# A change to a kernel

A Trainium2 kernel in raw Bass. Each change is traced through the code before it is run; then its result is given, and at the end why.

## The reference

~~~python
import numpy as np
import jax
import jax.numpy as jnp
def _softmax(x, axis=-1):
    return jax.nn.softmax(x, axis=axis)
def _gelu(x):
    return jax.nn.gelu(x, approximate=True)
def _silu(x):
    return jax.nn.silu(x)
def _sigmoid(x):
    return jax.nn.sigmoid(x)
def _layernorm(x, axis=-1, eps=1e-05):
    m = jnp.mean(x, axis=axis, keepdims=True)
    v = jnp.var(x, axis=axis, keepdims=True)
    return (x - m) / jnp.sqrt(v + eps)
def _scatter_add(tgt, idx, src, axis=0):
    return tgt.at[idx].add(src)
def _segment_sum(src, seg, n):
    return jax.ops.segment_sum(src, seg, n)
kernel_name = 'mk_prb_d1_jaxref_r4_d96c4e'
def setup_inputs(seed: int=0):
    np.random.seed(seed)
    _w = jnp.asarray
    def _L0_attn_setup():
        import jax, jax.numpy as jnp
        import numpy as np
        D_MODEL = 256
        B, S = (4, 1024)
        def _linear_scan(x_scan, a):
            def combine(l, r):
                al, xl = l
                ar, xr = r
                return (al * ar, ar * xl + xr)
            _, h = jax.lax.associative_scan(combine, (a, x_scan), axis=1)
            return h
        key = jax.random.key(seed)
        ks = jax.random.split(key, 4)
        scale = 1.0 / np.sqrt(D_MODEL)
        return {'x': jax.random.normal(ks[0], (B, S, D_MODEL), dtype=jnp.float32), 'Wg': jax.random.normal(ks[1], (D_MODEL, D_MODEL), dtype=jnp.float32) * scale, 'bg': jnp.zeros((D_MODEL,), dtype=jnp.float32), 'Wv': jax.random.normal(ks[2], (D_MODEL, D_MODEL), dtype=jnp.float32) * scale, 'bv': jnp.zeros((D_MODEL,), dtype=jnp.float32), 'Wd': jax.random.normal(ks[3], (D_MODEL, D_MODEL), dtype=jnp.float32) * scale, 'bd': jnp.ones((D_MODEL,), dtype=jnp.float32)}
    _L0_attn_in = _L0_attn_setup()
    def _L0_ffn_setup():
        import jax, jax.numpy as jnp
        import numpy as np
        B, S, D, E, TOP_K = (2, 256, 256, 8, 2)
        H = 4 * D
        key = jax.random.key(seed)
        ks = jax.random.split(key, 12)
        sc = 0.02
        return {'x': jax.random.normal(ks[0], (B, S, D), jnp.float32), 'Wg': jax.random.normal(ks[1], (E, D), jnp.float32) * sc, 'bg': jnp.zeros((E,), jnp.float32), 'bias': jnp.zeros((E,), jnp.float32), 'W1': jax.random.normal(ks[2], (E, H, D), jnp.float32) * sc, 'b1': jnp.zeros((E, H), jnp.float32), 'W2': jax.random.normal(ks[3], (E, D, H), jnp.float32) * sc, 'b2': jnp.zeros((E, D), jnp.float32), 'Ws1': jax.random.normal(ks[4], (H, D), jnp.float32) * sc, 'bs1': jnp.zeros((H,), jnp.float32), 'Ws2': jax.random.normal(ks[5], (D, H), jnp.float32) * sc, 'bs2': jnp.zeros((D,), jnp.float32)}
    _L0_ffn_in = _L0_ffn_setup()
    _d = {'L0_attn_x': _L0_attn_in['x'], 'L0_attn_Wg': _L0_attn_in['Wg'], 'L0_attn_bg': _L0_attn_in['bg'], 'L0_attn_Wv': _L0_attn_in['Wv'], 'L0_attn_bv': _L0_attn_in['bv'], 'L0_attn_Wd': _L0_attn_in['Wd'], 'L0_attn_bd': _L0_attn_in['bd'], 'L0_ffn_Wg': _L0_ffn_in['Wg'], 'L0_ffn_bg': _L0_ffn_in['bg'], 'L0_ffn_bias': _L0_ffn_in['bias'], 'L0_ffn_W1': _L0_ffn_in['W1'], 'L0_ffn_b1': _L0_ffn_in['b1'], 'L0_ffn_W2': _L0_ffn_in['W2'], 'L0_ffn_b2': _L0_ffn_in['b2'], 'L0_ffn_Ws1': _L0_ffn_in['Ws1'], 'L0_ffn_bs1': _L0_ffn_in['bs1'], 'L0_ffn_Ws2': _L0_ffn_in['Ws2'], 'L0_ffn_bs2': _L0_ffn_in['bs2']}
    _x0 = _d['L0_attn_x']
    _d['L0_attn_x'] = jax.random.normal(jax.random.fold_in(jax.random.key(seed), 1), (8, 512, 256), dtype=_x0.dtype)
    del _x0
    return _d
def reference(L0_attn_x, L0_attn_Wg, L0_attn_bg, L0_attn_Wv, L0_attn_bv, L0_attn_Wd, L0_attn_bd, L0_ffn_Wg, L0_ffn_bg, L0_ffn_bias, L0_ffn_W1, L0_ffn_b1, L0_ffn_W2, L0_ffn_b2, L0_ffn_Ws1, L0_ffn_bs1, L0_ffn_Ws2, L0_ffn_bs2):
    def _L0_attn_ref(x, Wg, bg, Wv, bv, Wd, bd):
        import jax, jax.numpy as jnp
        import numpy as np
        D_MODEL = 256
        B, S = (4, 1024)
        def _linear_scan(x_scan, a):
            def combine(l, r):
                al, xl = l
                ar, xr = r
                return (al * ar, ar * xl + xr)
            _, h = jax.lax.associative_scan(combine, (a, x_scan), axis=1)
            return h
        g = jnp.einsum('bsd,de->bse', x, Wg) + bg
        v = jnp.einsum('bsd,de->bse', x, Wv) + bv
        d = jnp.einsum('bsd,de->bse', x, Wd) + bd
        x_scan = jax.nn.sigmoid(g) * jnp.tanh(v)
        a = 0.001 + 0.998 * jax.nn.sigmoid(d)
        return _linear_scan(x_scan, a)
    def _L0_ffn_ref(x, Wg, bg, bias, W1, b1, W2, b2, Ws1, bs1, Ws2, bs2):
        import jax, jax.numpy as jnp
        import numpy as np
        B, S, D, E, TOP_K = (2, 256, 256, 8, 2)
        H = 4 * D
        b, s, d = x.shape
        xf = x.reshape(-1, d)
        T = xf.shape[0]
        scores = jax.nn.sigmoid(xf @ Wg.T + bg + bias)
        top_scores, top_idx = jax.lax.top_k(scores, TOP_K)
        weights = jnp.zeros((T, E), scores.dtype)
        weights = weights.at[jnp.arange(T)[:, None], top_idx].add(top_scores)
        h = jax.nn.gelu(jnp.einsum('td,ehd->teh', xf, W1) + b1, approximate=False)
        eo = jnp.einsum('teh,edh->ted', h, W2) + b2
        combined = jnp.einsum('ted,te->td', eo, weights)
        shared = jax.nn.gelu(xf @ Ws1.T + bs1, approximate=False) @ Ws2.T + bs2
        return (shared + combined).reshape(b, s, d)
    x = L0_attn_x
    xn = _layernorm(x, axis=-1)
    x = x + _L0_attn_ref(xn, L0_attn_Wg, L0_attn_bg, L0_attn_Wv, L0_attn_bv, L0_attn_Wd, L0_attn_bd) + _L0_ffn_ref(xn, L0_ffn_Wg, L0_ffn_bg, L0_ffn_bias, L0_ffn_W1, L0_ffn_b1, L0_ffn_W2, L0_ffn_b2, L0_ffn_Ws1, L0_ffn_bs1, L0_ffn_Ws2, L0_ffn_bs2)
    return x
_drawn_inputs = setup_inputs
def setup_inputs(seed=0):
    import zlib
    import numpy as np
    out = dict(_drawn_inputs(seed))
    spreads = {'L0_attn_bg': (0.0, 0.471),
     'L0_attn_bv': (0.0, 0.1),
     'L0_attn_bd': (1.0, 0.2),
     'L0_ffn_bg': (0.0, 0.1),
     'L0_ffn_bias': (0.0, 0.1),
     'L0_ffn_b1': (0.0, 0.31),
     'L0_ffn_b2': (0.0, 0.1),
     'L0_ffn_bs1': (0.0, 0.268),
     'L0_ffn_bs2': (0.0, 0.1)}
    factors = {}
    for name, (base, spread) in spreads.items():
        noise = np.random.default_rng([zlib.crc32(name.encode()), seed]).standard_normal(out[name].shape)
        drawn = base * np.exp(spread * noise) if base else spread * noise
        out[name] = jnp.asarray(drawn.astype(out[name].dtype))
    for name, factor in factors.items():
        out[name] = (out[name] * factor).astype(out[name].dtype)
    return out
~~~

## The kernel

This version passes the check below. Parts that the changes do not touch are left out, as marked.

~~~python
from contextlib import ExitStack, contextmanager
import concourse.bass as bass
from concourse import mybir
F32, F16, I32, U32 = mybir.dt.float32, mybir.dt.float16, mybir.dt.int32, mybir.dt.uint32
ALU, ACT, AX = mybir.AluOpType, mybir.ActivationFunctionType, mybir.AxisListType
P = 128
SEQS, SEQ, D, H, E = 8, 512, 256, 1024, 8
TOKENS = SEQS * SEQ
TPB = SEQ // P
KD, KH = D // P, H // P
ROWS, MID, LOW = 256, 128, 64
NA, NB, NC = 28, 8, 7
SLOTS = NA + NB + NC
FIRST = NA // 2
SIZES = (ROWS,) * FIRST + (MID,) + (ROWS, LOW, ROWS, MID) * (NC - 1) + (ROWS, ROWS, LOW, MID)
DEEP = 4
LIST = E * TOKENS + 4 * ROWS
NW = E + 1
HALF = KD * H
WSET = 4 * HALF
GATES = 3 * D
GCOL = GATES + E
# ... lines 23 to 28 left out
RING = 4
# ... lines 30 to 36 left out
COLUMN = {ROWS: 0, MID: NA, LOW: NA + NB}
assert [SIZES.count(r) for r in (ROWS, MID, LOW)] == [NA, NB, NC]
PER = 45
NPAR = 12
# ... lines 41 to 46 stand in the diff
        self.got, self.added = got, added
        self.column = kth + COLUMN[rows]
        self.u, self.units = c % 2, UNITS[rows]
        self.tiles, self.parts = max(rows // P, 1), min(rows, P)
def ahead(n, c):
    return Slot(n, c, ROWS, n, n * KH, (n - c % DEEP) * 8 + 32, (n - c % 2) * 16 + 32)
def order(n):
    if not 0 <= n < SLOTS:
        return None
    past = SIZES[:n]
    dmas = [16 * max(r // P, 1) for r in SIZES[:n + 1]]
    return Slot(n, n, SIZES[n], past.count(SIZES[n]), sum(UNITS[r] for r in past), sum(dmas[n % DEEP::DEEP]),
                sum(dmas[n % 2::2]))
# ... lines 60 to 62 left out
    return next((order(n) for n in range(s.n - 1, -1, -1) if shares(order(n)) == shares(s)), None)
class Tally:
    def __init__(self, eng, sem):
        self.eng, self.sem, self.base, self.k = eng, sem, 0, 0
# ... lines 67 to 72 left out
    def loop(self, trips, per):
        start = self.k
        assert not self.base
        with self.eng.Fori(0, trips) as i:
            self.base, self.k = i * per + start, 0
            yield i
            assert self.k == per, self.k
        self.base, self.k = 0, start + trips * per
def layer(nc, x, w1, w2, gates, b1, b2, gbias, sbias, out):
    ctx = ExitStack()
    with ctx:
        def sb(name, shape, dt):
            return ctx.enter_context(nc.sbuf_tensor(name, shape, dt))
        def sem(name):
            return ctx.enter_context(nc.semaphore(name))
        xhl_dram = nc.dram_tensor("xhl_rows", (TOKENS + ROWS, 2 * D), F16, kind="Internal").ap()
        list_dram = nc.dram_tensor("lists", (LIST, 2), U32, kind="Internal").ap()
        W = sb("W", [P, NW * WSET], F16)
# ... lines 91 to 93 left out
        stage = [sb(f"stage{i}", [P, HALF], F32) for i in range(2)]
        rows = [sb(f"rows{i}", [P, 4 * SEQ], F16) for i in range(2)]
        arena = sb("arena", [P, 7680], F32)
# ... lines 97 to 101 left out
        before = sb("before", [P, P], F16)
        ones = sb("ones", [P, P], F16)
        onesf = sb("onesf", [P, P], F32)
# ... lines 105 to 132 left out
        late = arena[:, 7168 + KD * LOW:7168 + KD * LOW + 256]
        factors = [small[:, 200 + 2 * i:202 + 2 * i] for i in range(2)]
        yT = arena[:, 7168:7168 + KD * LOW]
        last = (NW - 1) * WSET
        gw_flat = W[:, last:last + 2 * KD * GCOL].rearrange("p (s n) -> p s n", s=2)
        gw = W[:, last:last + 2 * KD * GCOL].rearrange("p (s c n) -> p s c n", s=2, c=KD)
        at = last + 2 * KD * GCOL
# ... lines 140 to 148 stand in the diff
        ssq, total, bound, root = small[:, 234:238], small[:, 48:50], small[:, 50:51], small[:, 52:54]
        pw, scl = small[:, 56:59], small[:, 64:66]
# ... lines 151 to 154 left out
        count = small[:, 124:132]
        count_i, pad_i = small[:, 132:140].bitcast(I32), small[:, 140:148].bitcast(I32)
        pad, pad_end, room = small[:, 148:156], small[:, 156:164], small[:, 164:172]
        twos_i, twos = rt[:, 472:480].bitcast(I32), rt[:, 480:488]
        item_at, item_at_i = rt[:, 488:488 + TAIL], rt[:, 504:504 + TAIL].bitcast(I32)
        ones_e, lows_e, mid_end, low_end = onesf[:, 0:8], onesf[:, 8:16], onesf[:, 16:25], onesf[:, 25:33]
        step_mid, step_low, both, room_low = onesf[:, 33:42], onesf[:, 42:50], onesf[:, 50:58], onesf[:, 58:66]
        ones_i, lows_i = onesf[:, 66:74].bitcast(I32), onesf[:, 74:82].bitcast(I32)
        item_sets, item_addr, item_used = (late[:, 193 + i * TAIL:193 + (i + 1) * TAIL] for i in range(3))
        scratch = small[:, 172:173]
        carry, ebase = small[:, 176:184], small[:, 184:192]
        one = small[:, 192:200]
        top_z = small[:, 200:208].rearrange("p (k t) -> p k t", k=2)
# ... lines 168 to 192 left out
        ps_low16 = [ps_e[i][:, :].bitcast(F16) for i in (3, 1)]
# ... lines 194 to 200 stand in the diff
        spare_ok = sem("spare_ok")
        spare_out = sem("spare_out")
        stage_used = [[sem(f"stage_used{l}{part}") for part in range(2)] for l in range(2)]
        gw_ok = sem("gw_ok")
        ssq_ok, norm_ok, scale_ok, whi_ok = sem("ssq_ok"), sem("norm_ok"), sem("scale_ok"), sem("whi_ok")
        var_ok, rs_ok, xs_ok, xhi_ok, xhl_ok = (sem(n) for n in ("var_ok", "rs_ok", "xs_ok", "xhi_ok", "xhl_ok"))
        b1_ok, iota_ok, bias_half = sem("b1_ok"), sem("iota_ok"), sem("bias_half")
        xhl_out = sem("xhl_out")
        xT_ps, xT_ok = sem("xT_ps"), sem("xT_ok")
        logit_ps, top_ok, tanh_ok, mask_ok, rank_ps = (
            sem(n) for n in ("logit_ps", "top_ok", "tanh_ok", "mask_ok", "rank_ps"))
        place_ok, entry_ok = sem("place_ok"), sem("entry_ok")
        list_out = [sem(f"list_out{i}") for i in range(2)]
        ev_ps, ev_act = sem("ev_ps"), sem("ev_act")
        hhl_ok, y_ps, y_ok = sem("hhl_ok"), sem("y_ps"), sem("y_ok")
        dec_ok = sem("dec_ok")
        scan_ok, scanT_ps, r_ok = sem("scan_ok"), sem("scanT_ps"), sem("r_ok")
        o_out = sem("o_out")
        route_ok = sem("route_ok")
        rows_list_in = [sem(f"rows_list_in{i}") for i in range(DEEP)]
        adds_list_in = [sem(f"adds_list_in{i}") for i in range(DEEP)]
        b2_in = [sem(f"b2_in{i}") for i in range(DEEP)]
        rows_in = [sem(f"rows_in{i}") for i in range(DEEP)]
        low_w1_in, low_w2_in, mid_w1_in = (sem(n) for n in ("low_w1_in", "low_w2_in", "mid_w1_in"))
        yT_ok, yT_ps, add_ok = sem("yT_ok"), sem("yT_ps"), sem("add_ok")
        rowsT_ps, rowsT_ok = sem("rowsT_ps"), sem("rowsT_ok")
        par_in = [sem(f"par_in{i}") for i in range(DEEP)]
        add_out = [sem(f"add_out{i}") for i in range(2)]
        dve_own, pool_own = sem("dve_own"), sem("pool_own")
# ... lines 230 to 233 left out
        w1_v = w1.rearrange("e (c p) h -> e p c h", p=P)
        w2_v = w2.rearrange("e (j p) d -> e p j d", p=P)
        def chunks(ap, n):
            return ap.rearrange("p (t n) -> p t n", t=n)
        @block.sync
        def _(sp):
            def load_x(b):
# ... lines 241 to 249 stand in the diff
                for part in range(2):
                    load_w(l, part, 0)
            sp.dma_start(PT[:, :, 4:NPAR], b1).then_inc(tab_in, 16)
            sp.dma_start(gb, gbias[0].partition_broadcast(P)).then_inc(tab_in, 16)
            sp.dma_start(gb2, gbias[1].partition_broadcast(P)).then_inc(tab_in, 16)
# ... lines 255 to 263 stand in the diff
            sp.dma_start(list_v[P:LIST // ROWS], spare[0:LIST // ROWS - P]).then_inc(spare_out, 16)
            sp.dma_start(xhl_dram[TOKENS:].rearrange("(p t) d -> p (t d)", t=2),
                         zeros.bitcast(F16)).then_inc(spare_out, 16)
            sp.dma_start(out[TOKENS:].rearrange("(p t) d -> p (t d)", t=2), zeros).then_inc(spare_out, 16)
# ... lines 268 to 270 left out
            def store_base(b):
# ... lines 272 to 293 stand in the diff
                    for u in range(2):
# ... lines 295 to 303 left out
                    def set_values(s):
                        w = set_of(s)
                        sp.dma_start(par[s.c][:, :].unsqueeze(1), PT[:, bass.ds(w, 1), :]).then_inc(par_in[s.c], 16)
                        sp.dma_start(b2rows[s.c][:, :].unsqueeze(1), b2[bass.ds(w, 1), :].partition_broadcast(
                            P)).then_inc(b2_in[s.c], 16)
                    for n in range(DEEP):
                        load_list(order(n), slot_rows, rows_list_in, None if n else first_at)
# ... lines 311 to 317 stand in the diff
                sp.wait_ge(rows_in[s.c], s.got)
                load_list(s4, slot_rows, rows_list_in)
            def values_of(s, s2):
                if s.n < 2:
# ... lines 322 to 327 stand in the diff
                    sp.wait_ge(add_out[s.u], s.added - 16 * s.tiles)
                load_list(s2, slot_adds, adds_list_in)
            def low_weights(s, l, used):
                if s.kth == 0:
                    for part in range(2):
                        sp.wait_ge(stage_used[l][part], NW)
                else:
                    sp.wait_ge(y_ps, used.unit + used.units + H_A + RING)
                sp.dma_start((low_w1, low_w2)[l], W[:, bass.ds(set_of(s) * WSET + l * 2 * HALF, 2 * HALF)]).then_inc(
                    (low_w1_in, low_w2_in)[l], 16)
            def mid_weights(s, used):
# ... lines 339 to 342 left out
                sp.dma_start(mid_w1, W[:, bass.ds(set_of(s) * WSET, 2 * HALF)]).then_inc(mid_w1_in, 16)
            small = [order(n) for n in range(SLOTS) if SIZES[n] < ROWS]
            lows, mids = ([s for s in small if s.rows == r] for r in (LOW, MID))
            for n in range(SLOTS):
# ... lines 347 to 362 left out
                for k in range(1, NB):
                    if n == mids[k - 1].n + 1:
# ... lines 365 to 370 stand in the diff
        @block.gpsimd
        def _(pool):
            own = Tally(pool, pool_own)
            def made(ins):
# ... lines 375 to 377 left out
            pool.memset(onesf[:, :], 2.0).then_inc(const_ok, 1)
# ... lines 379 to 453 left out
            def scatter_add(s):
                if s.n:
                    pool.wait_ge(add_out[1 - s.u], order(s.n - 1).added)
# ... lines 457 to 468 left out
            for n in range(SLOTS):
# ... lines 470 to 473 left out
                scatter_add(order(n))
        @block.scalar
# ... lines 476 to 491 stand in the diff
            def high_part(n, l, part):
                if (l, part) == (0, 0):
# ... lines 494 to 500 stand in the diff
                act.wait_ge(xs_ok, b)
                A(xhl[:, :, 0:D], chunks(xs, TPB), ACT.Copy).then_inc(xhi_ok, 1)
            def x_T(b, u, i):
                act.wait_ge(xT_ps, b * 2 + i + 1)
                A(xT[u][:, 2 * i:2 * i + 2, :], chunks(ps_t16, 2), ACT.Copy).then_inc(xT_ok, 1)
            def score(b):
                act.wait_ge(top_ok, b + 1)
                A(top_t, small[:, 200:208], ACT.Tanh, scale=0.5).then_inc(tanh_ok, 1)
# ... lines 509 to 517 left out
            def gelu_wide(b, u, i):
                act.wait_ge(ev_ps, b * EVENTS + PROJ + i + 1)
                act.wait_ge(hhl_ok, b * KH + i + 1 + RING - WIDE)
                A(h32w[i % WIDE], ps_e[(2 * u + PROJ + i) % RING][:, :], ACT.Gelu, bias=PT[:, 0, 4 + i:5 + i],
                  scale=PT[:, 0, 0:1]).then_inc(ev_act, 1)
            def gelu(s, i, first=False):
# ... lines 524 to 527 left out
                for jj in range(e):
                    c = slice(jj * r, (jj + 1) * r)
                    ins = A(h32[k][:, c], ps_e[k][:, c], ACT.Gelu, bias=p[:, 4 + e * i + jj:5 + e * i + jj],
# ... lines 531 to 538 left out
            def normed(b, u):
                act.wait_ge(rs_ok, b + 1)
                act.wait_ge(xhl_ok, b)
                for t in range(TPB):
                    ins = A(xs[:, t * D:(t + 1) * D], xt[u][:, t * D:(t + 1) * D], ACT.Identity, bias=shift[:, t:t + 1],
                            scale=rs[:, t:t + 1])
                ins.then_inc(xs_ok, 1)
            def opening():
# ... lines 547 to 557 left out
                act.wait_ge(set_ok, 1)
                gelu_wide(0, 0, 0)
                high_part(0, 1, 1)
# ... lines 561 to 583 stand in the diff
                    if i in (2, 5):
                        decay(b, i // 3)
# ... lines 586 to 609 stand in the diff
                    for i in range(2):
# ... lines 611 to 617 left out
            A(ssq[:, 2:4], graw[:, 0:2], ACT.Square).then_inc(ssq_ok, 1)
# ... lines 619 to 622 left out
            act.wait_ge(scale_ok, 1)
            A(gw[:, 0, :, 0:D], chunks(graw, KD)[:, :, 0:D], ACT.Copy, scale=scl[:, 0:1]).then_inc(ghi_half, 1)
            x_T(0, 0, 0)
            A(gw[:, 0, :, D:GCOL], chunks(graw, KD)[:, :, D:GCOL], ACT.Copy, scale=scl[:, 0:1]).then_inc(whi_ok, 1)
            for part in range(4):
                squares(0, part // 2, part % 2)
            act.wait_ge(bias_half, 1)
            opening()
            with act.Fori(0, SEQS // 2 - 1) as it:
# ... lines 632 to 641 stand in the diff
                    rows_T(turn2)
            def small_slot(s, turn2=None):
                act.wait_ge(par_in[s.c], (s.n - s.c) * 4 + 16)
                for k in range(s.units):
                    gelu(s, k)
# ... lines 647 to 655 stand in the diff
        @block.vector
        def _(dve):
# ... lines 658 to 662 left out
            def scales(n):
                dve.wait_ge(norm_ok, 1 if n is None else n + 2)
                sums = ps_y[0][:, 0:4] if n is None or isinstance(n, int) and n == 0 else ps_l[:, 128:132]
                if isinstance(n, int) and n == 0:
                    own.mark(V.tensor_scalar(b1red, ps_y[0][:, 8:8 + NW], 0.5, None, ALU.mult))
                root_i, pw_i, scl_i = root.bitcast(I32), pw[:, 2:3].bitcast(I32), scl.bitcast(I32)
                seq(V.tensor_reduce(total, sums.rearrange("p (l q) -> p l q", q=2), AX.X, ALU.add))
                seq(V.tensor_scalar(total.bitcast(I32), total.bitcast(I32), SMALLEST, 0.5, ALU.max, ALU.mult))
                seq(V.tensor_scalar(root_i, total.bitcast(I32), EXPONENT, None, ALU.bitwise_and))
                V.tensor_scalar(scl_i[:, 0:2], root_i, -1.0, float((268 - 63) << 23), ALU.mult,
                                ALU.add).then_inc(scale_ok, 1)
                if n is None:
                    own.mark(V.tensor_scalar(a_gate, root[:, 0:1], 2.0 ** 63 / (TOP * XSCALE), None, ALU.mult))
                    own.mark(V.tensor_scalar(a_half, root[:, 0:1], 2.0 ** 62 / (TOP * XSCALE), None, ALU.mult))
                    return
                set_ = PT[:, bass.ds(n, 1), :].squeeze(1)
                seq(V.tensor_scalar(bound, root[:, 0:1], 2.0 ** 68, b1red[:, bass.ds(n, 1)], ALU.mult, ALU.add))
                own.mark(V.tensor_scalar(set_[:, 0:1], root[:, 0:1], 2.0 ** 63 / (TOP * XSCALE), None, ALU.mult))
                seq(V.tensor_scalar(pw_i, bound.bitcast(I32), EXPONENT, None, ALU.bitwise_and))
                own.mark(V.tensor_scalar(set_[:, 1:2].bitcast(I32), pw_i, -1.0, float(268 << 23), ALU.mult, ALU.add))
                if isinstance(n, int) and n == NW - 1:
                    own.settle()
                V.tensor_scalar(set_[:, 2:3], root[:, 1:2], 2.0 ** 63 / TOP ** 2, pw[:, 2:3], ALU.mult,
                                ALU.mult).then_inc(set_ok, 1)
            def low_part(n, l, part):
# ... lines 688 to 694 stand in the diff
            def variances(b, u):
# ... lines 696 to 711 left out
            def first_low():
                for i, made in enumerate((xhi_half, xhi_ok)):
                    t = slice(2 * i, 2 * i + 2)
                    dve.wait_ge(made, 2 - i)
                    ins = V.tensor_tensor(xhl[:, t, D:2 * D], chunks(xs, TPB)[:, t, :], xhl[:, t, 0:D], ALU.subtract)
# ... lines 717 to 797 left out
            def opening():
# ... lines 799 to 817 left out
                dve.wait_ge(bs2_in, 16)
# ... lines 819 to 832 stand in the diff
            def sequence(b, u, last_=False):
                if last_:
# ... lines 835 to 841 stand in the diff
                    shared_result(b - 1, 0)
# ... lines 843 to 853 left out
                for i in range(KH):
                    split_wide(b, i)
                    if i == 0:
                        if not last_:
                            places(b, u)
                        scan(b, 1)
# ... lines 860 to 866 stand in the diff
                        dve.wait_ge(o_out, b * 16)
# ... lines 868 to 878 stand in the diff
                    seq(V.tensor_tensor(count, carry, ebase, ALU.subtract))
                    seq(V.tensor_scalar(count_i, count, float(LOW - 1), None, ALU.add))
                    seq(V.tensor_scalar(pad_i, count_i, -LOW, None, ALU.bitwise_and))
                    seq(V.tensor_scalar(twos_i, pad_i, -ROWS, None, ALU.bitwise_and))
# ... lines 883 to 1021 left out
            def result(s):
# ... lines 1023 to 1027 left out
                for t in range(s.tiles):
                    r, c = s.parts, slice(t * D, (t + 1) * D)
                    if s.rows == LOW:
                        src, factor = ps_l[0:r, 0:D], slot_adds[s.c][0:r, 0, 1:2].bitcast(F32)
                    else:
# ... lines 1033 to 1039 stand in the diff
                        turn(back)
                    if j == 1 and back is not None and back.rows != LOW:
                        result(back)
                    if j == 2 and back is not None and back.rows == LOW:
                        result(back)
                    if j in late:
# ... lines 1046 to 1051 stand in the diff
                    if k == 0 and back.rows == LOW:
                        turn(back)
# ... lines 1054 to 1056 left out
                        bias_rows(s)
            slot(order(0), None, late={1: 0, 2: 1, 4: 2, 5: 3}, first=True)
# ... lines 1059 to 1067 stand in the diff
                (slot if SIZES[n] == ROWS else small_slot)(order(n), order(n - 1))
            result(order(SLOTS - 1))
        @block.tensor
        def _(pe):
            T = nc.tensor
            PASSES = ((0, 0), (0, 1), (1, 0))
            def x_transposes(b, i, to=ps_t16):
                for q in range(2):
                    for t in range(TPB):
                        c = (2 * i + q) * P
                        ins = T.transpose(to[:, q * SEQ + t * P:q * SEQ + (t + 1) * P], xhl[:, t, c:c + P],
                                          ident[:, :])
                ins.then_inc(xT_ps, 1)
            def norm_sum(n, sums):
                pe.wait_ge(ssq_ok, n + 2)
                T.matmul(sums, onesf[:, :], ssq, start=True, stop=True).then_inc(norm_ok, 1)
            def logits(b, u, first):
# ... lines 1085 to 1091 stand in the diff
                        ins = T.matmul(ps_l[:, 2 * t * E:(2 * t + 2 - xp) * E], xT[u][:, 2 * xp + c, t * P:(t + 1) * P],
                                       gw[:, 0:2 - xp, c, GATES:GCOL], start=n == 0, stop=n == 2 * KD - 1,
                                       skip_group_check=True)
                ins.then_inc(logit_ps, 1)
            def ranks(b):
                pe.wait_ge(top_ok, b + 1)
                for v in range(TPB + 1):
                    n = min(TPB + 1 - v, TPB) * E
                    ins = T.matmul(ps_l[:, 64 + v * E:64 + v * E + n], (ones if v else before)[:, :],
                                   mask[:, 0:n], start=v == 0, stop=v == TPB, skip_group_check=True)
                ins.then_inc(rank_ps, 1)
            def scan_transposes(b, i):
                for t in range(2 * i, 2 * i + 2):
                    for ch in range(KD):
                        o = (t % 2) * D + ch * P
                        ins = T.transpose(ps_t[:, o:o + P], tv[ch][:, t * P:(t + 1) * P], identf[:, :])
                ins.then_inc(scanT_ps, 1)
            def projection(b, u, i):
                ch, g = divmod(i, 3)
                pe.wait_ge(ev_act, b * EVENTS + i + 1)
                for n in range(3 * KD):
                    c, (xp, wp) = n // 3, PASSES[n % 3]
                    o = g * D + ch * P
                    ins = T.matmul(ps_e[(2 * u + i) % RING][:, :], gw[:, wp, c, o:o + P], xT[u][:, 2 * xp + c, :],
# ... lines 1116 to 1119 left out
            def layer1(ev, bank_, rhs, j, w):
                pe.wait_ge(ev_act, ev + 1)
                for n in range(3 * KD):
                    c, (wp, xp) = n // 3, PASSES[n % 3]
                    ins = T.matmul(bank_, weights(w, wp * HALF + c * H + j * P, P), rhs[:, 2 * xp + c, :],
# ... lines 1125 to 1182 left out
            def row_transposes(s):
# ... lines 1184 to 1186 left out
                for q in range(4):
                    for t in range(s.tiles):
                        o = (q * s.tiles + t) * r
                        ins = T.transpose(ps_t16[:, o:o + r], xg[s.c][0:r, t, q * P:(q + 1) * P], ident[0:r, 0:r])
# ... lines 1191 to 1194 left out
            def sequence(b, u, first=False, last_=False):
# ... lines 1196 to 1201 left out
                for k in range(int(first), PROJ + AHEAD):
                    if k == PROJ and first:
                        for part in range(2):
                            pe.wait_ge(stage_used[0][part], 1)
# ... lines 1206 to 1212 left out
                for i in range(KH):
# ... lines 1214 to 1222 left out
                    if first and i % 4 == 0:
# ... lines 1224 to 1232 stand in the diff
                    if i == 2 + 2 * first:
# ... lines 1234 to 1243 left out
                    if i == 5 and not first and not last_:
                        pe.wait_ge(xT_ok, b * 2 + 3)
# ... lines 1246 to 1257 stand in the diff
            for i in range(4 * WARM - 8):
                T.matmul(ps_e[2][:, 0:P], ones[:, :], ones[:, :], start=True, stop=True)
            norm_sum(-1, ps_y[0][:, 0:4])
# ... lines 1261 to 1272 left out
            def slot(s, nxt, w, turn1=None, turn2=None, back=None, later=None, ready=None):
                w_next = ready
                for j in range(s.units):
                    i = j + AHEAD
                    if i < s.units:
                        first_layer(s, i, w)
# ... lines 1279 to 1284 stand in the diff
                                w_later = weight_set(later)
                        first_layer(nxt, i - s.units, w_next)
                    second_layer(s, j, w)
                    if j == (1 if s.rows == ROWS else 0) and back is not None:
# ... lines 1289 to 1294 stand in the diff
            for n in range(FIRST - 2):
                s = order(n)
                slot(s, order(n + 1), weight_set(s), turn1=order(n + 1))
            for n in range(FIRST - 2, FIRST):
# ... lines 1299 to 1301 left out
                w = slot(s, order(n + 1), weight_set(s) if n == FIRST - 2 else w, turn1=order(n + 1),
                         turn2=order(n + 2) if n == FIRST - 1 else None)
            for n in range(FIRST, SLOTS):
                low_next = n + 1 < SLOTS and SIZES[n + 1] == LOW
                w = slot(order(n), order(n + 1), w, turn2=order(n + 2),
                         back=order(n - 1) if SIZES[n - 1] == LOW else None,
# ... lines 1308 to 1331 left out
~~~

## The check

Each version is built for the chip and then run in the instruction-level simulator with its race detector on. The run must end, and the outputs must be finite and agree with the reference within bounds. A version can fail by a data race, a semaphore race, a deadlock, NaN or inf, wrong values, a read of memory that it has not written, or a refusal by the build. The simulator fills memory that was never written with NaN and refuses most reads of bytes that still belong to an earlier tile.

## Change 1, to the kernel above

~~~diff
--- before.py
+++ after.py
@@ -41,6 +41,7 @@
 SPREAD = {None: (10, 11, 13, 14, 16, 18, 20), SEQS - 2: (9, 10, 11, 12, 13, 14, 15), SEQS - 1: (3, 4, 5, 5, 6, 7, 8)}
 FIXED = NA - 1
 TAIL = SLOTS - FIXED
+FREE = -(-(TOKENS - (E - 1) * (ROWS - 1)) // ROWS)
 class Slot:
     def __init__(self, n, c, rows, kth, unit, got, added):
         self.n, self.c, self.rows, self.kth, self.unit = n, c % DEEP, rows, kth, unit
@@ -140,9 +141,6 @@
         xhl = W[:, at:at + 4 * SEQ].rearrange("p (t n) -> p t n", t=TPB)
         xs = W[:, at + 4 * SEQ:at + 8 * SEQ].bitcast(F32)
         assert at + 8 * SEQ <= NW * WSET
-        early = W[:, (NW - 2) * WSET:(NW - 1) * WSET].bitcast(F32)
-        def landing(n, l):
-            return early[:, l * HALF:(l + 1) * HALF] if isinstance(n, int) and n == 1 else stage[l][:, :]
         stats = small[:, 0:24].rearrange("p (t n) -> p t n", t=TPB)
         mv = small[:, 24:32].rearrange("p (t n) -> p t n", t=TPB)
         ve, rs, neghalf, half = small[:, 32:36], small[:, 36:40], small[:, 40:44], small[:, 44:46]
@@ -194,7 +192,6 @@
         ps_l = bank[7]
         x_in = [sem(f"x_in{i}") for i in range(2)]
         w_in = [[sem(f"w_in{l}{part}") for part in range(2)] for l in range(2)]
-        early_in = [[sem(f"early_in{l}{part}") for part in range(2)] for l in range(2)]
         gate_in, tab_in, bs2_in = sem("gate_in"), sem("tab_in"), sem("bs2_in")
         xhi_half, ghi_half, set_ok = sem("xhi_half"), sem("ghi_half"), sem("set_ok")
         const_ok = sem("const_ok")
@@ -241,9 +238,8 @@
                 sp.dma_start(chunks(xt[b % 2], TPB), x_v[b]).then_inc(x_in[b % 2], 16)
             def load_w(layer_, part, n):
                 c = (KD, KH)[layer_] // 2
-                sp.dma_start(chunks(landing(n, layer_)[:, part * HALF // 2:(part + 1) * HALF // 2], c),
-                             (w1_v, w2_v)[layer_][n][:, part * c:(part + 1) * c, :]).then_inc(
-                                 (early_in if n == 1 else w_in)[layer_][part], 16)
+                sp.dma_start(chunks(stage[layer_][:, part * HALF // 2:(part + 1) * HALF // 2], c),
+                             (w1_v, w2_v)[layer_][n][:, part * c:(part + 1) * c, :]).then_inc(w_in[layer_][part], 16)
             load_x(0)
             sp.dma_start(chunks(graw, KD), gates.rearrange("(c p) n -> p c n", p=P)).then_inc(gate_in, 16)
             for l in range(2):
@@ -255,9 +251,6 @@
             sp.dma_start(sbt, sbias).then_inc(tab_in, 16)
             sp.dma_start(bs2[:, :], b2[0].partition_broadcast(P)).then_inc(bs2_in, 16)
             load_x(1)
-            for l in range(2):
-                for part in range(2):
-                    load_w(l, part, 1)
             sp.wait_ge(spare_ok, 2)
             list_v = list_dram.rearrange("(b r) c -> b (r c)", r=ROWS)
             sp.dma_start(list_v[0:P], spare).then_inc(spare_out, 16)
@@ -272,22 +265,24 @@
                 sp.wait_ge(y_ok, 2 * b + 2 + 2)
                 sp.dma_start(out_v[b], chunks(acc, TPB)).then_inc(o_out, 16)
             def next_weights(n, l, part):
-                sp.wait_ge(stage_used[l][part], n if n > 2 else 1)
+                sp.wait_ge(stage_used[l][part], n)
                 load_w(l, part, n)
             store_xhl(0)
+            for part in range(2):
+                next_weights(1, 0, part)
             for b in range(SEQS):
                 if b:
                     for part in range(2):
-                        next_weights(b + 1, 1, part)
+                        next_weights(b, 1, part)
                     store_base(b - 1)
                 if b + 1 < SEQS:
                     store_xhl(b + 1)
                 if b + 2 < SEQS:
                     sp.wait_ge(r_ok, 2 * b + 2)
                     load_x(b + 2)
-                if b + 2 < NW:
+                if b:
                     for part in range(2):
-                        next_weights(b + 2, 0, part)
+                        next_weights(b + 1, 0, part)
                 if b == SEQS - 1:
                     sp.wait_ge(route_ok, 1)
                     first_at = sp.value_load(slot_at[0:1, 0:1], min_val=0, max_val=LIST - ROWS)
@@ -311,7 +306,7 @@
                     for n in range(2):
                         load_list(order(n), slot_adds, adds_list_in)
                         if n == 0:
-                            sp.wait_ge(set_ok, NW)
+                            sp.wait_ge(set_ok, NW - 1)
                         set_values(order(n))
                     store_base(b)
             def rows_list(s, s4):
@@ -322,6 +317,8 @@
                     sp.wait_ge(o_out, 16 * SEQS)
                 else:
                     sp.wait_ge(y_ok, s.n + S_A + 1)
+                if s2.n == FREE:
+                    sp.wait_ge(set_ok, NW)
                 set_values(s2)
             def adds_list(s, s2):
                 if s.n >= 2:
@@ -365,6 +362,9 @@
                         mid_weights(mids[k], mids[k - 1])
                 if n + 2 < SLOTS:
                     adds_list(s, order(n + 2))
+                if n == 0:
+                    for part in range(2):
+                        next_weights(NW - 1, 1, part)
             sp.wait_ge(o_out, 16 * SEQS)
             for u in range(2):
                 sp.wait_ge(add_out[u], order(SLOTS - 1 - u).added)
@@ -476,16 +476,11 @@
         def _(act):
             A = nc.scalar.activation
             def squares(n, l, part):
-                if isinstance(n, int) and n < 2:
-                    act.wait_ge((w_in, early_in)[n][l][part], 16)
-                else:
-                    act.wait_ge(w_in[l][part], n * 16)
+                act.wait_ge(w_in[l][part], n * 16 + 16)
                 if (l, part) == (0, 0):
                     act.wait_ge(norm_ok, n + 1)
                 o = n * WSET + l * 2 * HALF + part * HALF // 2
-                if isinstance(n, int) and n == NW - 1:
-                    o = (at + 4 * SEQ if l == 0 else n * WSET) + part * HALF // 2
-                ins = A(W[:, bass.ds(o, HALF // 2)], landing(n, l)[:, part * HALF // 2:(part + 1) * HALF // 2],
+                ins = A(W[:, bass.ds(o, HALF // 2)], stage[l][:, part * HALF // 2:(part + 1) * HALF // 2],
                         ACT.Square, accum_out=ssq[:, 2 * l + part:2 * l + part + 1])
                 if (l, part) == (1, 1):
                     ins.then_inc(ssq_ok, 1)
@@ -494,7 +489,7 @@
                     act.wait_ge(scale_ok, n + 2)
                     A(scratch_a, half[:, 0:1], ACT.Copy)
                 o = n * WSET + l * 2 * HALF + part * HALF // 2
-                ins = A(W[:, bass.ds(o, HALF // 2)], landing(n, l)[:, part * HALF // 2:(part + 1) * HALF // 2],
+                ins = A(W[:, bass.ds(o, HALF // 2)], stage[l][:, part * HALF // 2:(part + 1) * HALF // 2],
                         ACT.Copy, scale=scl[:, l:l + 1])
                 ins.then_inc(whi_ok, 1)
             def x_high(b):
@@ -561,23 +556,15 @@
                 gelu_wide(0, 0, 1)
                 decay(0, 1)
                 score(0)
-                squares(1, 0, 0)
                 gelu_wide(0, 0, 2)
-                squares(1, 0, 1)
                 gelu_wide(0, 0, 3)
-                squares(1, 1, 0)
-                squares(1, 1, 1)
                 normed(1, 1)
                 gelu_wide(0, 0, 4)
                 act.wait_ge(xhl_out, 16)
                 x_high(1)
-                gelu_wide(0, 0, 5)
-                gelu_wide(0, 0, 6)
-                gelu_wide(0, 0, 7)
-                for part in range(3):
-                    high_part(1, part // 2, part % 2)
+                for i in range(5, KH):
+                    gelu_wide(0, 0, i)
                 x_T(1, 1, 0)
-                high_part(1, 1, 1)
             def sequence(b, u, last_=False):
                 for i in range(PROJ):
                     projection(b, u, i)
@@ -586,24 +573,24 @@
                     if i == 1:
                         if last_:
                             score(b)
-                        squares(b + 1, 0, 0)
+                        squares(b, 0, 0)
                     if i == 4:
                         if not last_:
                             score(b)
-                        squares(b + 1, 0, 1)
+                        squares(b, 0, 1)
                 if last_:
                     act.wait_ge(xhl_out, 16 * SEQS)
                 for i in range(KH):
                     gelu_wide(b, u, i)
                     if i in ((1, 2) if last_ else (0, 1)):
-                        squares(b + 1, 1, i - last_)
+                        squares(b, 1, i - last_)
                     if i == 1 and not last_:
                         normed(b + 1, 1 - u)
                     if i == 2 and not last_:
                         act.wait_ge(xhl_out, b * 16 + 16)
                         x_high(b + 1)
                     if 0 <= i - 3 < 4:
-                        high_part(b + 1, (i - 3) // 2, (i - 3) % 2)
+                        high_part(b, (i - 3) // 2, (i - 3) % 2)
                 if last_:
                     rows_T(order(0))
                 else:
@@ -632,10 +619,12 @@
                 for v in range(2):
                     sequence(it * 2 + 1 + v, (1 + v) % 2)
             sequence(SEQS - 1, 1, last_=True)
-            def slot(s, turn1=None, turn2=None, first=False):
+            def slot(s, turn1=None, turn2=None, first=False, part_of=None):
                 act.wait_ge(par_in[s.c], (s.n - s.c) * 4 + 16)
                 for j in range(KH):
                     gelu(s, j, first)
+                    if part_of is not None and j in (1, 3, 5, 6):
+                        part_of(NW - 1, *{1: (0, 0), 3: (0, 1), 5: (1, 0), 6: (1, 1)}[j])
                     if j == 4 and turn1 is not None:
                         rows_T(turn1)
                 if turn2 is not None:
@@ -647,9 +636,11 @@
                 if turn2 is not None:
                     rows_T(turn2)
             slot(order(0), order(1), first=True)
-            with act.Fori(0, 3) as it:
+            for n in range(1, 5):
+                slot(order(n), order(n + 1), part_of={1: squares, 4: high_part}.get(n))
+            with act.Fori(0, 2) as it:
                 for v in range(4):
-                    slot(ahead(it * 4 + 1 + v, 1 + v), ahead(it * 4 + 2 + v, 2 + v))
+                    slot(ahead(it * 4 + 5 + v, 5 + v), ahead(it * 4 + 6 + v, 6 + v))
             slot(order(FIRST - 1), order(FIRST), order(FIRST + 1))
             for n in range(FIRST, SLOTS):
                 (slot if SIZES[n] == ROWS else small_slot)(order(n), turn2=order(n + 2))
@@ -688,7 +679,7 @@
                 dve.wait_ge(whi_ok, n * 4 + 2 + 2 * l + part)
                 o = n * WSET + l * 2 * HALF + part * HALF // 2
                 ins = V.scalar_tensor_tensor(out=W[:, bass.ds(o + HALF, HALF // 2)],
-                                             in0=landing(n, l)[:, part * HALF // 2:(part + 1) * HALF // 2],
+                                             in0=stage[l][:, part * HALF // 2:(part + 1) * HALF // 2],
                                              scalar=scl[:, l:l + 1], in1=W[:, bass.ds(o, HALF // 2)], op0=ALU.mult,
                                              op1=ALU.subtract)
                 ins.then_inc(stage_used[l][part], 1)
@@ -819,14 +810,11 @@
                 own.mark(V.tensor_scalar(bs2[:, :], bs2[:, :], 0.5, None, ALU.mult))
                 residual(0, 0, 0)
                 split_wide(0, 5)
-                scales(1)
                 residual(0, 0, 1)
                 split_wide(0, 6)
                 split_wide(0, 7)
                 x_low(1)
                 low_turned(1, 1)
-                for part in range(2):
-                    low_part(1, 0, part)
                 dve.wait_ge(iota_ok, 1)
                 own.mark(V.tensor_copy(starts, starts_i))
                 own.mark(V.tensor_copy(item_at, item_at_i))
@@ -835,7 +823,8 @@
                     for part in range(5):
                         best_two(b, part)
                 for part in range(2):
-                    low_part(b, 1, part)
+                    if not isinstance(b, int) or b > 1:
+                        low_part(b - 1, 1, part)
                     if last_ and part == 0:
                         places(b, u)
                 if not last_:
@@ -860,7 +849,7 @@
                     if last_ and i in (0, 1):
                         tables(i)
                     if i == (2 if last_ else 1):
-                        scales(b + 1)
+                        scales(b)
                     if i == 2:
                         if not last_:
                             x_low(b + 1)
@@ -868,11 +857,11 @@
                     if i in (2, 3):
                         residual(b, u, i - 2)
                     if i == 4 and not last_:
-                        low_part(b + 1, 0, 0)
+                        low_part(b, 0, 0)
                     if last_ and i >= 4:
-                        low_part(b + 1, (i - 4) // 2, (i - 4) % 2)
+                        low_part(b, (i - 4) // 2, (i - 4) % 2)
                 if not last_:
-                    low_part(b + 1, 0, 1)
+                    low_part(b, 0, 1)
             def tables(part):
                 if part == 0:
                     own.settle()
@@ -1033,7 +1022,7 @@
                         src, factor = ps_y[s.u][:, c], factors[s.u][:, t:t + 1]
                     V.scalar_tensor_tensor(out=y_sb[shares(s)][0:r, c], in0=src, scalar=factor, in1=y_sb[shares(s)][0:r, c],
                                            op0=ALU.mult, op1=ALU.add).then_inc(add_ok if t < s.tiles - 1 else y_ok, 1)
-            def slot(s, back, late=(), first=False):
+            def slot(s, back, late=(), first=False, low=None):
                 for j in range(KH):
                     split_h(s, j, first)
                     if j == 0 and back is not None and back.rows == LOW:
@@ -1046,6 +1035,8 @@
                         late_tables(late[j])
                     if j == 5:
                         bias_rows(s)
+                    if j == 3 and low is not None:
+                        low_part(NW - 1, *low)
             def small_slot(s, back):
                 for k in range(s.units):
                     split_h(s, k)
@@ -1059,9 +1050,12 @@
             slot(order(1), order(0), late={1: 4, 2: 5, 4: 6, 5: 7})
             slot(order(2), order(1), late={1: 8, 2: 9, 4: 10, 5: 11})
             slot(order(3), order(2), late={1: 12, 2: 13, 4: 14})
-            with own.loop(2, 4 * (KH + 3)) as it:
+            scales(NW - 1)
+            for n in range(4, 8):
+                slot(order(n), order(n - 1), low=divmod(n - 4, 2))
+            with own.loop(1, 4 * (KH + 3)) as it:
                 for v in range(4):
-                    slot(ahead(it * 4 + 4 + v, v), ahead(it * 4 + 3 + v, 3 + v))
+                    slot(ahead(it * 4 + 8 + v, v), ahead(it * 4 + 7 + v, 3 + v))
             slot(order(FIRST - 2), order(FIRST - 3))
             slot(order(FIRST - 1), order(FIRST - 2))
             for n in range(FIRST, SLOTS):
@@ -1085,7 +1079,7 @@
                 pe.wait_ge(xT_ok, b * 2 + 2)
                 if not first:
                     pe.wait_ge(place_ok, b)
-                    pe.wait_ge(scale_ok, b + 2)
+                    pe.wait_ge(scale_ok, b + 1)
                 for t in range(TPB):
                     for n in range(2 * KD):
                         c, xp = n // 2, n % 2
@@ -1224,9 +1218,9 @@
                         pe.wait_ge(stage_used[1][i // 4], 1)
                     pe.wait_ge(hhl_ok, b * KH + i + 1 + RING)
                     layer2(hhlw[i % WIDE], ps_y, i, None)
-                    if i == (4 if first else last_):
+                    if i == last_ and not first:
                         pe.wait_ge(place_ok, b + 1)
-                        norm_sum(b + 1, ps_l[:, 128:132])
+                        norm_sum(b, ps_l[:, 128:132])
                     if i == 1 + 2 * first:
                         pe.wait_ge(scan_ok, b * 2 + 2)
                         scan_transposes(b, 0)
@@ -1246,12 +1240,12 @@
                         x_transposes(b + 1, 1)
                 if last_:
                     for part in range(2):
-                        pe.wait_ge(stage_used[0][part], NW)
+                        pe.wait_ge(stage_used[0][part], NW - 1)
                     pe.wait_ge(rowsT_ok, 1)
                     for j in range(AHEAD):
                         first_layer(order(0), j, w)
                     for part in range(2):
-                        pe.wait_ge(stage_used[1][part], NW)
+                        pe.wait_ge(stage_used[1][part], NW - 1)
             pe.nop().then_inc(scanT_ps, 2)
             pe.nop().then_inc(y_ps, RING)
             pe.wait_ge(const_ok, 5)
@@ -1279,6 +1273,10 @@
                     elif nxt is not None:
                         if i == s.units:
                             pe.wait_ge(rowsT_ok, nxt.n + 1)
+                            if nxt.n == FREE:
+                                for l in range(2):
+                                    for part in range(2):
+                                        pe.wait_ge(stage_used[l][part], NW)
                             if nxt.rows != LOW and ready is None:
                                 w_next = weight_set(nxt)
                             if later is not None:
@@ -1289,6 +1287,8 @@
                         turn_back(back)
                     if j == 2 and turn1 is not None:
                         row_transposes(turn1)
+                    if (s.n, j) == (2, 4):
+                        norm_sum(NW - 1, ps_l[:, 128:132])
                     if j == (4 if s.rows == ROWS else 0) and turn2 is not None:
                         row_transposes(turn2)
                 return w_later if later is not None else w_next
~~~

### Trace

1. Hunks in order.
 - Adds `FREE`.
 - Drops `early`, `landing` and `early_in`; every weight load lands in `stage`.
 - SP: weight set n loads one sequence later; set 8's second half loads at slot 0; `set_ok` thresholds move.
 - ACT: `squares`/`high_part` move from `b + 1` to `b`; set 8's squares go to slot 1 and its high parts to slot 4; the loop is re-cut.
 - DVE: `scales(b)`, `low_part(b)`; `scales(NW - 1)` after slot 3, low parts in slots 4 to 7; the loop is re-cut.
 - PE: `logits` threshold, `norm_sum(b)`, `stage_used` thresholds, waits at `FREE`, and `norm_sum(NW - 1, ps_l[:, 128:132])` at slot 2, j=4.

2. `FREE`: 4096 - 7*255 = 2311, divided by 256 and rounded up, is 10. The last expert can hold at most 4096 of 8192 entries, so the other seven hold 4096 or more and fill at least ten full blocks. If full blocks are listed expert by expert, slots 0 to 9 never use set 8. `FIRST` is 14, so slot 10 is a ROWS slot. The bound is sound; the listing code is left out.

3. Load counts. `w_in` receives 16 per load, so set n reaches 16n+16, which `n * 16 + 16` awaits. `next_weights(n)` waits for `stage_used >= n`: sets 0 to n-1 consumed. At b=0 set 1 part l=0 loads; at b=1 set 1 l=1 and set 2 l=0; at b=7 set 7 l=1 and set 8 l=0, which waits for 8, supplied by `low_part(7, 0, ...)` at i=4,5 of the last sequence. Set 8 l=1 at SP slot 0 waits for `stage_used[1] >= 8`, supplied at i=6,7. No cycle appears.

4. `low_part(b - 1, 1, part)` is skipped only for an integer b of 1. A symbolic b=1 would repeat set 0. The guard itself implies a peeled first sequence; the calling lines on DVE are left out.

5. Norm and scale counts. `norm_sum(-1)` makes `norm_ok` 1, set 0 makes 2, set b makes b+2, set 8 makes 10. `scales(8)` awaits 10. `scale_ok` reaches n+2, so `high_part(8)` awaiting 10 is met. `logits` awaits b+1, which is `scales(b-1)`, the last reader of `ps_l[:, 128:132]`. `set_ok` is 8 after `scales(7)`, matching `NW - 1`, then 9 before slot 10's values.

6. Loops. ACT: slots 1 to 4, then 5 to 12 in two trips of four, then 13. DVE: 4 to 7, 8 to 11 in one trip, then 12 and 13. Residues modulo 4 match: `ahead(it*4+8+v, v)` and `ahead(it*4+5+v, 5+v)`. `low_part` increments only `stage_used`, so the `own` tally is not disturbed by it.

7. W's last set also holds `gw`, `xhl` and `xs`. The old code diverted `squares(NW - 1)` to scratch because they were live. Now squares write there in ACT slot 1, after the last sequence. The old code's `high_part(8)` already overwrote that area within the last sequence, and ACT awaits `xhl_out` of `16 * SEQS` there. PE's `gw` reads precede the `ev_ps` events that ACT consumed. That question closes.

8. New read at PE slot 2: `T.matmul(sums, onesf[:, :], ssq, ...)`. Who owns `onesf` then? The pool fills it with 2.0 once. The kernel also names `ones_e, lows_e, mid_end, low_end = onesf[:, 0:8], ...`, then `step_mid, step_low, both, room_low`, and `ones_i, lows_i = onesf[:, 66:74].bitcast(I32), onesf[:, 74:82].bitcast(I32)`. Columns 0 to 81 are recycled as routing tables for the mid and low blocks.

9. When are they written? Before the change `norm_sum(8)` ran in the last sequence at i=1 and `scales(8)` at i=2, so the matrix was dead before the first expert slot. The tail tables are built by `late_tables`: slot 0 runs pieces 0 to 3, slot 1 pieces 4 to 7, slot 2 pieces 8 to 11, slot 3 pieces 12 to 14. The bodies are left out, so the exact piece is not visible. The names belong to tail bookkeeping, and `item_sets`, `item_addr`, `item_used` must be built from them. Writing them in `tables(0/1)` would have met the old i=1 matmul. Does any printed line refill `onesf` with 2.0? None does, and no hunk moves the aliases or gives `norm_sum` another matrix.

10. Timing at PE slot 2, j=4. PE has consumed `split_h` results of slots 0 and 1 and of slot 2 up to about j=4, so DVE has already issued pieces 0 to 9. Pieces 10 and 11 follow `split_h` of j=4 and 5 and need no answer from `norm_sum`; if one of them writes `onesf`, that write is unordered with the read. Early pieces are more likely to make the per-expert columns, later ones the item lists.

11. Consequence. Output partition m receives the sum over k of `onesf[k, m] * ssq[k, :]`, so partitions 0 to 81 get table values as factors instead of 2.0. Columns 66 to 81 hold small int32 values, which as fp32 bits are zero or subnormal; their sums fall to about zero. `scales(8)` then floors `total` at `SMALLEST`, whose value is left out, and forms `scl` as a power of two near 2^15 over the root. For the true total, about 2*262144*0.0004 = 210, weights stay inside fp16. With a floored total the factor is enormous, and `high_part(8)` writes weights beyond 65504 into F16 `W`. The low part then subtracts an infinity, and an expert matmul mixes infinities of both signs. Partitions with large table values would instead lose precision or take mismatched scales across the contraction.

12. `ps_l` at slot 2 holds no LOW result, since LOW slots begin after slot 13, so bank 7 has no other printed user there.

13. Weighing. Semaphore arithmetic, loops and set timing hold. The fault is the delayed `norm_sum(NW - 1)` reading an `onesf` already reused for routing tables. The certain part is corrupted scales for the last expert, most likely overflowing to infinity or NaN; finite wrong values come second, and a reported race on a late piece third. The forecast rests on `late_tables` writing these views, whose body is not visible.

Verdict before the run: it produces NaN or inf (chance of passing: 12 in 100).

### Result

The version produced NaN or inf.

~~~text
NonfiniteError: W has 26624 nonfinite elements, 20.3125%
~~~

## Trying a fix

Steps 8 to 11 found it. The 26624 elements are 26 partitions of one 1024-column part of `W` (20.3125% of 131072): likely 16 from columns 66 to 81 of `onesf`, 10 from other tables. The late `norm_sum(NW - 1, ...)` needs an untouched 2.0 matrix.

~~~diff
--- before.py
+++ after.py
@@ -141,5 +141,6 @@
         xhl = W[:, at:at + 4 * SEQ].rearrange("p (t n) -> p t n", t=TPB)
         xs = W[:, at + 4 * SEQ:at + 8 * SEQ].bitcast(F32)
-        assert at + 8 * SEQ <= NW * WSET
+        assert at + 8 * SEQ <= NW * WSET - 2 * P
+        doubles = W[:, NW * WSET - 2 * P:NW * WSET].bitcast(F32)
         stats = small[:, 0:24].rearrange("p (t n) -> p t n", t=TPB)
         mv = small[:, 24:32].rearrange("p (t n) -> p t n", t=TPB)
@@ -1047,4 +1048,5 @@
                     if k == 3:
                         bias_rows(s)
+            nc.vector.memset(doubles, 2.0)
             slot(order(0), None, late={1: 0, 2: 1, 4: 2, 5: 3}, first=True)
             slot(order(1), order(0), late={1: 4, 2: 5, 4: 6, 5: 7})
@@ -1073,7 +1075,7 @@
                                           ident[:, :])
                 ins.then_inc(xT_ps, 1)
-            def norm_sum(n, sums):
+            def norm_sum(n, sums, twos_by=onesf[:, :]):
                 pe.wait_ge(ssq_ok, n + 2)
-                T.matmul(sums, onesf[:, :], ssq, start=True, stop=True).then_inc(norm_ok, 1)
+                T.matmul(sums, twos_by, ssq, start=True, stop=True).then_inc(norm_ok, 1)
             def logits(b, u, first):
                 pe.wait_ge(xT_ok, b * 2 + 2)
@@ -1289,5 +1291,5 @@
                         row_transposes(turn1)
                     if (s.n, j) == (2, 4):
-                        norm_sum(NW - 1, ps_l[:, 128:132])
+                        norm_sum(NW - 1, ps_l[:, 128:132], doubles)
                     if j == (4 if s.rows == ROWS else 0) and turn2 is not None:
                         row_transposes(turn2)
~~~

`doubles` is the tail of set 8's low half, beyond `xs` and both square outputs. The vector engine fills it before slot 0, so later `hhl_ok` counts should order it before the slot 2 matmul, and `low_part` overwrites it only after `norm_ok`. No space or semaphore count is added. The remaining risk is another left-out alias, such as `b1red` or the `small` columns, reused by the late tables; that is the smaller weight. Chance of passing: 80 in 100.

The patched version passed the check.

The run confirms that an untouched 2.0 matrix for the late `norm_sum` is enough; the patched version was not run on a chip. The patch cures the fault and keeps every move of the change, giving up 256 columns of `W` until `low_part` and adding one memset. That the message means 26 partitions is a reading: it gives a number of elements and a percentage, and names no partition. No run tested the place of the fill alone. Moving the aliases `ones_e` to `lows_i` off `onesf` should mend it too, if no left-out line names another view of it.

## Why change 1 failed

The rule comes from the code: `onesf` is the all-2.0 matrix of `norm_sum`, and its low columns are also routing tables, so it may be read only until those are written. In the passing kernel the last `norm_sum` ran in the last sequence, and `scales` there waited on `norm_ok` before the vector queue reached `late_tables`. A chip would compute the same bad factors in the failing version (not run).

The trace in hindsight. Steps 8, 9 and 11 decided it. Step 7 is inexact: the old `squares(NW - 1)` went to `at + 4 * SEQ` and to `n * WSET`, which are `xs` and the start of `gw` in that same set, not a separate scratch; its conclusion stands. Step 11 singled out 16 columns; if the count stands for whole partitions, at least ten columns outside those also gave tiny or negative sums, and which ones is not printed. Steps 2, 4, 9, 10 and 11 rested in part on left-out lines. The results bear out that tables were in `onesf` before the matmul. Step 10's possible race with a late piece was not what stopped the run; the patched version lacks it, since that matmul now reads `doubles`, which no late piece is seen to write.

To carry over. When a change moves a read of a constant buffer later, list every alias of that buffer and check whether any alias is written between the old place of the read and the new one.
